# PSUM bank assignment, waits, stores and split of the last slice in the closing groups (q = 29, 30, 31) of the residual kernel

A Trainium2 kernel in raw Bass, reviewed for correctness before it was run.

## The reference

~~~python
import numpy as np
import jax
import jax.numpy as jnp
def _softmax(x, axis=-1):
    return jax.nn.softmax(x, axis=axis)
def _gelu(x):
    return jax.nn.gelu(x, approximate=True)
def _silu(x):
    return jax.nn.silu(x)
def _sigmoid(x):
    return jax.nn.sigmoid(x)
def _layernorm(x, axis=-1, eps=1e-05):
    m = jnp.mean(x, axis=axis, keepdims=True)
    v = jnp.var(x, axis=axis, keepdims=True)
    return (x - m) / jnp.sqrt(v + eps)
def _scatter_add(tgt, idx, src, axis=0):
    return tgt.at[idx].add(src)
def _segment_sum(src, seg, n):
    return jax.ops.segment_sum(src, seg, n)
kernel_name = 'mk_cond_resid_d4_seqx_r4_5d671f'
def setup_inputs(seed: int=0):
    np.random.seed(seed)
    _w = jnp.asarray
    def _rec_inputs():
        import jax
        import jax.numpy as jnp
        _rk = jax.random.key(seed)
        x = -0.000125 + 0.9999 * jax.random.normal(jax.random.fold_in(_rk, 1), (128, 64, 1024), jnp.float32)
        _lenS = 64 - jax.random.randint(jax.random.fold_in(_rk, 7), (128,), 0, max(1, 64 // 4) + 1, jnp.int32)
        _lenS2 = 64 - jax.random.randint(jax.random.fold_in(_rk, 8), (128,), 0, max(1, 64 // 4) + 1, jnp.int32)
        cond_128 = 0.0061147 + 1.02565 * jax.random.normal(jax.random.fold_in(_rk, 11), (128, 128), jnp.float32)
        fside_S_0 = -0.022604 + 0.987366 * jax.random.normal(jax.random.fold_in(_rk, 12), (64,), jnp.float32)
        return (x, cond_128, fside_S_0)
    x, cond_128, fside_S_0 = _rec_inputs()
    def _L0_cond_setup():
        import jax, jax.numpy as jnp
        import numpy as np
        from jax import lax
        N, C_IN, L = (32, 64, 1024)
        C_OUT, K, GROUPS = (64, 9, 4)
        C_DIM, PAD, STRIDE = (128, 4, 1)
        key = jax.random.key(seed)
        k1, k2, k3, k4, k5 = jax.random.split(key, 5)
        x = jax.random.normal(k1, (N, C_IN, L), dtype=jnp.float32)
        c = jax.random.normal(k2, (N, C_DIM), dtype=jnp.float32)
        weight = jax.random.normal(k3, (C_OUT, C_IN // GROUPS, K), dtype=jnp.float32)
        c_weight = jax.random.normal(k4, (C_OUT, C_DIM), dtype=jnp.float32)
        bias = jax.random.normal(k5, (C_OUT,), dtype=jnp.float32)
        return {'x': x, 'c': c, 'weight': weight, 'c_weight': c_weight, 'bias': bias}
    _L0_cond_all = _L0_cond_setup()
    _L0_cond_in = {k: v for k, v in _L0_cond_all.items() if k in ('weight', 'c_weight')}
    del _L0_cond_all
    def _L1_cond_setup():
        import jax, jax.numpy as jnp
        import numpy as np
        K = 8
        T = 1.0
        D_EMBD = 128
        IN_C = 64
        OUT_C = 64
        BS = 32
        H = 1024
        HID = 128
        key = jax.random.key(seed)
        ks = jax.random.split(key, 10)
        s = lambda fan_in: 1.0 / np.sqrt(fan_in)
        return {'x': jax.random.normal(ks[0], (BS, IN_C, H), dtype=jnp.float32), 'embedding': jax.random.normal(ks[1], (BS, D_EMBD), dtype=jnp.float32), 'W0': jax.random.normal(ks[2], (D_EMBD, HID), dtype=jnp.float32) * s(D_EMBD), 'b0': jnp.zeros((HID,), dtype=jnp.float32), 'W1': jax.random.normal(ks[3], (HID, HID), dtype=jnp.float32) * s(HID), 'b1': jnp.zeros((HID,), dtype=jnp.float32), 'W2': jax.random.normal(ks[4], (HID, K), dtype=jnp.float32) * s(HID), 'b2': jnp.zeros((K,), dtype=jnp.float32), 'weight': jax.random.normal(ks[5], (K, OUT_C, IN_C, 1), dtype=jnp.float32) * s(IN_C), 'bias_k': jax.random.normal(ks[6], (K, OUT_C), dtype=jnp.float32) * 0.1}
    _L1_cond_all = _L1_cond_setup()
    _L1_cond_in = {k: v for k, v in _L1_cond_all.items() if k in ('W0', 'b0', 'W1', 'b1', 'W2', 'b2', 'weight', 'bias_k')}
    del _L1_cond_all
    def _L2_cond_setup():
        import jax, jax.numpy as jnp
        import numpy as np
        K = 8
        T = 1.0
        D_EMBD = 128
        IN_C = 64
        OUT_C = 64
        BS = 32
        H = 1024
        HID = 128
        key = jax.random.key(seed)
        ks = jax.random.split(key, 10)
        s = lambda fan_in: 1.0 / np.sqrt(fan_in)
        return {'x': jax.random.normal(ks[0], (BS, IN_C, H), dtype=jnp.float32), 'embedding': jax.random.normal(ks[1], (BS, D_EMBD), dtype=jnp.float32), 'W0': jax.random.normal(ks[2], (D_EMBD, HID), dtype=jnp.float32) * s(D_EMBD), 'b0': jnp.zeros((HID,), dtype=jnp.float32), 'W1': jax.random.normal(ks[3], (HID, HID), dtype=jnp.float32) * s(HID), 'b1': jnp.zeros((HID,), dtype=jnp.float32), 'W2': jax.random.normal(ks[4], (HID, K), dtype=jnp.float32) * s(HID), 'b2': jnp.zeros((K,), dtype=jnp.float32), 'weight': jax.random.normal(ks[5], (K, OUT_C, IN_C, 1), dtype=jnp.float32) * s(IN_C), 'bias_k': jax.random.normal(ks[6], (K, OUT_C), dtype=jnp.float32) * 0.1}
    _L2_cond_all = _L2_cond_setup()
    _L2_cond_in = {k: v for k, v in _L2_cond_all.items() if k in ('W0', 'b0', 'W1', 'b1', 'W2', 'b2', 'weight', 'bias_k')}
    del _L2_cond_all
    def _L3_cond_setup():
        import jax, jax.numpy as jnp
        import numpy as np
        K = 8
        T = 1.0
        D_EMBD = 128
        IN_C = 64
        OUT_C = 64
        BS = 32
        H = 1024
        HID = 128
        key = jax.random.key(seed)
        ks = jax.random.split(key, 10)
        s = lambda fan_in: 1.0 / np.sqrt(fan_in)
        return {'x': jax.random.normal(ks[0], (BS, IN_C, H), dtype=jnp.float32), 'embedding': jax.random.normal(ks[1], (BS, D_EMBD), dtype=jnp.float32), 'W0': jax.random.normal(ks[2], (D_EMBD, HID), dtype=jnp.float32) * s(D_EMBD), 'b0': jnp.zeros((HID,), dtype=jnp.float32), 'W1': jax.random.normal(ks[3], (HID, HID), dtype=jnp.float32) * s(HID), 'b1': jnp.zeros((HID,), dtype=jnp.float32), 'W2': jax.random.normal(ks[4], (HID, K), dtype=jnp.float32) * s(HID), 'b2': jnp.zeros((K,), dtype=jnp.float32), 'weight': jax.random.normal(ks[5], (K, OUT_C, IN_C, 1), dtype=jnp.float32) * s(IN_C), 'bias_k': jax.random.normal(ks[6], (K, OUT_C), dtype=jnp.float32) * 0.1}
    _L3_cond_all = _L3_cond_setup()
    _L3_cond_in = {k: v for k, v in _L3_cond_all.items() if k in ('W0', 'b0', 'W1', 'b1', 'W2', 'b2', 'weight', 'bias_k')}
    del _L3_cond_all
    return {'x': x, 'cond_128': cond_128, 'fside_S_0': fside_S_0, 'L0_cond_weight': _L0_cond_in['weight'], 'L0_cond_c_weight': _L0_cond_in['c_weight'], 'L1_cond_W0': _L1_cond_in['W0'], 'L1_cond_b0': _L1_cond_in['b0'], 'L1_cond_W1': _L1_cond_in['W1'], 'L1_cond_b1': _L1_cond_in['b1'], 'L1_cond_W2': _L1_cond_in['W2'], 'L1_cond_b2': _L1_cond_in['b2'], 'L1_cond_weight': _L1_cond_in['weight'], 'L1_cond_bias_k': _L1_cond_in['bias_k'], 'L2_cond_W0': _L2_cond_in['W0'], 'L2_cond_b0': _L2_cond_in['b0'], 'L2_cond_W1': _L2_cond_in['W1'], 'L2_cond_b1': _L2_cond_in['b1'], 'L2_cond_W2': _L2_cond_in['W2'], 'L2_cond_b2': _L2_cond_in['b2'], 'L2_cond_weight': _L2_cond_in['weight'], 'L2_cond_bias_k': _L2_cond_in['bias_k'], 'L3_cond_W0': _L3_cond_in['W0'], 'L3_cond_b0': _L3_cond_in['b0'], 'L3_cond_W1': _L3_cond_in['W1'], 'L3_cond_b1': _L3_cond_in['b1'], 'L3_cond_W2': _L3_cond_in['W2'], 'L3_cond_b2': _L3_cond_in['b2'], 'L3_cond_weight': _L3_cond_in['weight'], 'L3_cond_bias_k': _L3_cond_in['bias_k']}
def reference(x, cond_128, fside_S_0, L0_cond_weight, L0_cond_c_weight, L1_cond_W0, L1_cond_b0, L1_cond_W1, L1_cond_b1, L1_cond_W2, L1_cond_b2, L1_cond_weight, L1_cond_bias_k, L2_cond_W0, L2_cond_b0, L2_cond_W1, L2_cond_b1, L2_cond_W2, L2_cond_b2, L2_cond_weight, L2_cond_bias_k, L3_cond_W0, L3_cond_b0, L3_cond_W1, L3_cond_b1, L3_cond_W2, L3_cond_b2, L3_cond_weight, L3_cond_bias_k):
    import jax
    import jax.numpy as jnp
    def _L0_cond_ref(x, c, weight, c_weight, bias):
        import jax, jax.numpy as jnp
        import numpy as np
        from jax import lax
        N, C_IN, L = (32, 64, 1024)
        C_OUT, K, GROUPS = (64, 9, 4)
        C_DIM, PAD, STRIDE = (128, 4, 1)
        out = lax.conv_general_dilated(x, weight, window_strides=(STRIDE,), padding=[(PAD, PAD)], dimension_numbers=('NCH', 'OIH', 'NCH'), feature_group_count=GROUPS)
        ctx = jnp.einsum('nd,od->no', c, c_weight)
        out = out + ctx[:, :, None] + bias[None, :, None]
        return out
    def _L1_cond_ref(x, embedding, W0, b0, W1, b1, W2, b2, weight, bias_k):
        import jax, jax.numpy as jnp
        import numpy as np
        K = 8
        T = 1.0
        D_EMBD = 128
        IN_C = 64
        OUT_C = 64
        BS = 32
        H = 1024
        HID = 128
        h = jax.nn.gelu(embedding @ W0 + b0, approximate=False)
        h = jax.nn.gelu(h @ W1 + b1, approximate=False)
        att = jax.nn.softmax((h @ W2 + b2) / T, axis=-1)
        agg_w = jnp.einsum('bk,koi->boi', att, weight[..., 0])
        agg_b = att @ bias_k
        out = jnp.einsum('boi,bih->boh', agg_w, x) + agg_b[:, :, None]
        return out
    def _L2_cond_ref(x, embedding, W0, b0, W1, b1, W2, b2, weight, bias_k):
        import jax, jax.numpy as jnp
        import numpy as np
        K = 8
        T = 1.0
        D_EMBD = 128
        IN_C = 64
        OUT_C = 64
        BS = 32
        H = 1024
        HID = 128
        h = jax.nn.gelu(embedding @ W0 + b0, approximate=False)
        h = jax.nn.gelu(h @ W1 + b1, approximate=False)
        att = jax.nn.softmax((h @ W2 + b2) / T, axis=-1)
        agg_w = jnp.einsum('bk,koi->boi', att, weight[..., 0])
        agg_b = att @ bias_k
        out = jnp.einsum('boi,bih->boh', agg_w, x) + agg_b[:, :, None]
        return out
    def _L3_cond_ref(x, embedding, W0, b0, W1, b1, W2, b2, weight, bias_k):
        import jax, jax.numpy as jnp
        import numpy as np
        K = 8
        T = 1.0
        D_EMBD = 128
        IN_C = 64
        OUT_C = 64
        BS = 32
        H = 1024
        HID = 128
        h = jax.nn.gelu(embedding @ W0 + b0, approximate=False)
        h = jax.nn.gelu(h @ W1 + b1, approximate=False)
        att = jax.nn.softmax((h @ W2 + b2) / T, axis=-1)
        agg_w = jnp.einsum('bk,koi->boi', att, weight[..., 0])
        agg_b = att @ bias_k
        out = jnp.einsum('boi,bih->boh', agg_w, x) + agg_b[:, :, None]
        return out
    x = x + _L0_cond_ref(x, cond_128, L0_cond_weight, L0_cond_c_weight, fside_S_0)
    x = x + _L1_cond_ref(x, cond_128, L1_cond_W0, L1_cond_b0, L1_cond_W1, L1_cond_b1, L1_cond_W2, L1_cond_b2, L1_cond_weight, L1_cond_bias_k)
    x = x + _L2_cond_ref(x, cond_128, L2_cond_W0, L2_cond_b0, L2_cond_W1, L2_cond_b1, L2_cond_W2, L2_cond_b2, L2_cond_weight, L2_cond_bias_k)
    x = x + _L3_cond_ref(x, cond_128, L3_cond_W0, L3_cond_b0, L3_cond_W1, L3_cond_b1, L3_cond_W2, L3_cond_b2, L3_cond_weight, L3_cond_bias_k)
    return x
_drawn_inputs = setup_inputs
def setup_inputs(seed=0):
    import zlib
    import numpy as np
    out = dict(_drawn_inputs(seed))
    spreads = {'L1_cond_b0': (0.0, 0.705),
     'L1_cond_b1': (0.0, 0.497),
     'L1_cond_b2': (0.0, 0.397),
     'L2_cond_b0': (0.0, 0.752),
     'L2_cond_b1': (0.0, 0.412),
     'L2_cond_b2': (0.0, 0.511),
     'L3_cond_b0': (0.0, 0.622),
     'L3_cond_b1': (0.0, 0.424),
     'L3_cond_b2': (0.0, 0.319)}
    factors = {'L1_cond_bias_k': 33.013, 'L2_cond_bias_k': 33.839, 'L3_cond_bias_k': 38.737}
    for name, (base, spread) in spreads.items():
        noise = np.random.default_rng([zlib.crc32(name.encode()), seed]).standard_normal(out[name].shape)
        drawn = base * np.exp(spread * noise) if base else spread * noise
        out[name] = jnp.asarray(drawn.astype(out[name].dtype))
    for name, factor in factors.items():
        out[name] = (out[name] * factor).astype(out[name].dtype)
    return out
~~~

## The kernel before

This version passed the check below.

Parts that the change does not touch are left out, as marked.

~~~python
from contextlib import ExitStack
import numpy as np
import concourse.bass as bass
from concourse import mybir
F32 = mybir.dt.float32
F32R = mybir.dt.float32r
ALU = mybir.AluOpType
ACT = mybir.ActivationFunctionType
AX_X = mybir.AxisListType.X
B, C, L = 128, 64, 1024
G, CG = 4, 16
TAPS, PAD = 9, 4
PH = 8
J = L // PH
QP = PH // 2
JX = J + 1
S = 4
NQ = B // S
PR = S // 2
D = 128
K = 8
NL = 3
N = S * J
NH = C // 2
NG = 4
TG = NH // NG
NT = 2
NTAB = NT * TG
ACT_TAKES = (0, 2, 4, 6, 8, 10, 12, 14)
RS = 4
OWN = 2
CB = 8
RUN = C * C // CB
LQ = K // 2
def pair_row(l):
    return l // 2 + RS * (l % 2)
NET = dict(cond=B, w0=NL * D, b01=2 * NL, cw=C, fcol=1, w1=NL * D, w2=NL * K)
FIRST = NET["cond"] + NET["w0"] + NET["b01"]
EARLY = dict(net=sum(NET.values()), mixrow=NL * K * C, pair1=CB * 128, pair2=LQ * C, vadd=C)
ROW = dict(frow=C, b2=NL * K)
TOEP = dict(toep=2 * G * 128, eye_tap=2 * 128)
def columns(tile, widths):
    out, at = {}, 0
    for name, n in widths.items():
        out[name] = tile[:, at:at + n]
        at += n
    return out
def cond_resid_kernel(nc, x_h, net_h, kept_h, row_h, toep_h, mixrow_h, pairs_h, own_h, out_h):
    with ExitStack() as ctx:
        def sb(name, shape, dt=F32):
            return ctx.enter_context(nc.sbuf_tensor(name, shape, dt))
        def sem(name):
            return ctx.enter_context(nc.semaphore(name))
        bank = [ctx.enter_context(nc.psum_tensor(f"bank{i}", [128, 512], F32)) for i in range(8)]
        conv_ps, mix_ps = bank[0:4], bank[4:6]
        comp_ps = bank[6:8]
        def mix_bank(q, s):
            if isinstance(q, int) and q == NQ - 2:
                return conv_ps[s]
            if isinstance(q, int) and q == NQ - 1:
                return (mix_ps[0], mix_ps[1], comp_ps[0], comp_ps[1])[s]
            return mix_ps[s % 2]
        def result(q, par, s):
            if isinstance(q, int) and q == NQ - 1:
                return x_sb[:, 0].rearrange("p g s j -> p (g s j)")[:, s * QP * J:(s + 1) * QP * J]
            return out_sb[:, par, s, :]
        hid1_bank, hid2_bank = (bank[4], bank[6], bank[7]), bank[1:4]
        prod_bank = (bank[0], bank[6], bank[7], bank[5])
        t_bank = (bank[4], bank[6], bank[7], bank[2], bank[3])
        TB = len(t_bank)
        table = [sb(f"table{n}", [128, B // 2, 2, NH]) for n in range(NT)]
        early_sb = sb("early", [128, sum(EARLY.values())])
        early = columns(early_sb, EARLY)
        net, vadd = early["net"], early["vadd"]
        mixrow = early["mixrow"][0:C + 1].rearrange("p (n m) -> p n m", n=NL)
        at = EARLY["net"] + EARLY["mixrow"]
        pairs = early_sb[:, at:at + EARLY["pair1"] + EARLY["pair2"]]
        pair1 = early["pair1"].rearrange("j (c n) -> j c n", c=CB)
        pair2 = early["pair2"]
        ident = sb("ident", [128, 128])
        row = sb("row", [1, sum(ROW.values())])
        part = columns(net, NET)
        cond, cw = part["cond"], part["cw"]
        w0, w1, w2 = (part[n].rearrange("p (n m) -> p n m", n=NL) for n in ("w0", "w1", "w2"))
        b01 = part["b01"].rearrange("p (t n) -> p t n", t=2)
        fcol = part["fcol"][0:C, :]
        frow, b2 = columns(row, ROW).values()
        toep_hi = sb("toep_hi", [128, 2, G, 128], F32R)
        toep_lo = sb("toep_lo", [128, 2, G, 128], F32R)
        ybuf = sb("ybuf", [128, 2, 3, S * QP * J], F32R)
        blank = sb("blank", [128, 128])
        ones = sb("ones", [1, B])
        top = sb("top", [B, NL])
        expo = sb("expo", [B, NL, K])
        total = sb("total", [B, NL])
# ... lines 96 to 104 left out
        vdup = sb("vdup", [B, G, 2, CG])
        beta = sb("beta", [128, B])
        x_sb = sb("x_sb", [128, 2, G, S, JX])
        x_hi = sb("x_hi", [128, 2, G, S, JX], F32R)
        x_lo = sb("x_lo", [128, 2, G, S, JX], F32R)
        conv_sb = sb("conv_sb", [128, 2, G, N])
        out_sb = sb("out_sb", [128, 2, S, QP * J])
        mrow = [table[1][:].rearrange("p b h c -> p (b h c)"), out_sb[:].rearrange("p q s n -> p (q s n)")]
        y_sb, y_hi, y_lo = (ybuf[:, :, t].rearrange("p r (h s j) -> p r h s j", h=QP, s=S) for t in range(3))
        y_sb = y_sb.bitcast(F32)
        prod = conv_sb[:, 1].rearrange("p g n -> p (g n)").rearrange("p (l c k) -> p l c k", l=LQ, k=C)
# ... lines 116 to 120 left out
        a21_dup = sb("a21_dup", [128, 2, PR, 2, C])
        mix_hi = sb("mix_hi", [128, 2, S, 128], F32R)
        mix_lo = sb("mix_lo", [128, 2, S, 128], F32R)
        net0_in, net_in, kept_in, toep_in, pairs_in, mixrow_in = (
            sem(n) for n in ("net0_in", "net_in", "kept_in", "toep_in", "pairs_in", "mixrow_in"))
# ... lines 126 to 129 left out
        x_in = [sem("x_in0"), sem("x_in1")]
        stored = [sem("stored0"), sem("stored1")]
        blank_set = sem("blank_set")
        ones_set, toep_set, zeros_set = sem("ones_set"), sem("toep_set"), sem("zeros_set")
# ... lines 134 to 140 left out
        toep_hi_set, toep_lo_set = sem("toep_hi_set"), sem("toep_lo_set")
        xhi_set, xlo_set, conv_done, conv_out = (sem(n) for n in ("xhi_set", "xlo_set", "conv_done", "conv_out"))
        moved = [sem("moved0"), sem("moved1")]
        yhi_set, ylo_set = sem("yhi_set"), sem("ylo_set")
        yhi_first = sem("yhi_first")
        mix_zero = sem("mix_zero")
        comp_in, comp_done = sem("comp_in"), sem("comp_done")
        mixhi_set, mixlo_set = sem("mixhi_set"), sem("mixlo_set")
        mix_done, out_act, out_dve = sem("mix_done"), sem("out_act"), sem("out_dve")
        def act_banks(t):
            return sum(u in ACT_TAKES for u in range(t))
        def dve_banks(t):
            return t - act_banks(t)
        def table_part(t):
            n, c = divmod(t, TG)
            return (table[n][:, :, :, NG * c:NG * c + NG].rearrange("m p h i -> m (p h) i"),
                    t_bank[t % TB][:, :].rearrange("m (i b) -> m b i", i=NG))
        PEEL = 4
        MATS = 8
        def phase_part(t, par, r):
            rows = slice(C * r, C * r + C)
            return (t[rows, par].rearrange("p s (g r o) -> p (s g) r o", g=G, r=2)[:, :, r, :],
                    comp_ps[par][rows, 0:S * C].rearrange("p (a o) -> p a o", o=CG))
        def wait(eng, s, value):
            if not isinstance(value, int) or value > 0:
                eng.wait_ge(s, value)
        block = ctx.enter_context(nc.Block())
        @block.sync
        def _(sp):
            def load(q, par):
                sp.dma_start(x_sb[:, par].rearrange("p g s j -> p (g s j)"),
                             x_h[bass.ds(q * 128, 128), :]).then_inc(x_in[par], 16)
            def store(q, par):
                sp.wait_ge(out_dve, q + 1)
                sp.wait_ge(out_act, 3 * q + 3)
                sp.dma_start(out_h[bass.ds(q * 128, 128), :],
                             out_sb[:, par].rearrange("p s n -> p (s n)")).then_inc(stored[par], 16)
            def move(q, par, g):
                if g == 0:
                    wait(sp, ylo_set, 2 * q - 2)
                sp.wait_ge(conv_out, 4 * q + g + 1)
                sp.dma_start(y_sb[g::G, par].rearrange("p h s j -> p h (s j)"),
                             conv_sb[:, par, g, :]).then_inc(moved[par], 16)
# ... lines 184 to 193 left out
            sp.dma_start(mrow[1][OWN:RS * 2 * K:RS], own_h[K + 1:3 * K + 1]).then_inc(rows21_in, 16)
            at = OWN + RS * 2 * K
            sp.dma_start(mrow[1][at:at + 1].rearrange("o (c n) -> o c n", c=16),
                         own_h[3 * K + 1:].rearrange("o (c n) -> o c n", c=16)).then_inc(rows21_in, 16)
            sp.dma_start(mixrow, mixrow_h).then_inc(mixrow_in, 16)
            sp.wait_ge(pprod_act, 2)
            sp.wait_ge(pprod_dve, 2)
            for l in range(LQ):
                sp.dma_start(mrow[1][pair_row(l)::2 * RS].rearrange("m (a n) -> m a n", a=CB),
                             prod[:, l].rearrange("p c k -> p (c k)")).then_inc(rows21_in, 16)
            sp.wait_ge(toep_lo_set, 1)
            load(1, 1)
            sp.wait_ge(xhi_set, 1)
            sp.wait_ge(xlo_set, 1)
            load(2, 0)
            for g in range(G):
                move(0, 0, g)
            def step(q, par):
                if not isinstance(q, int) or q + 2 < NQ:
                    sp.wait_ge(xhi_set, q + 1)
                    sp.wait_ge(xlo_set, q + 1)
                    load(q + 2, par)
                move(q, par, 0)
                if not isinstance(q, int) or q >= 3:
                    store(q - 3, 1 - par)
                for g in range(1, G):
                    move(q, par, g)
            for q in range(1, PEEL):
                step(q, q % 2)
            with sp.Fori(PEEL // 2, NQ // 2 - 1) as it:
                step(2 * it, 0)
                step(2 * it + 1, 1)
            step(NQ - 2, 0)
            step(NQ - 1, 1)
            store(NQ - 3, 1)
            def store_part(q, par, s):
                if s % 2 == 0:
                    sp.wait_ge(out_act, 3 * q + s // 2 + 1)
                elif s == 3 and q < NQ - 1:
                    sp.wait_ge(out_act, 3 * q + 3)
                else:
                    sp.wait_ge(out_dve, q + 1 + s // 2)
                rows = slice(q * 128, q * 128 + 128)
                sp.dma_start(out_h[rows, s * QP * J:(s + 1) * QP * J], result(q, par, s)).then_inc(stored[par], 16)
            for s in (0, 2, 3, 1):
                store_part(NQ - 2, 0, s)
            for s in range(S):
                store_part(NQ - 1, 1, s)
            sp.wait_ge(stored[0], 16 * (NQ // 2 - 1 + S))
            sp.wait_ge(stored[1], 16 * (NQ // 2 - 1 + S))
        @block.gpsimd
        def _(pool):
            nc.gpsimd.memset(mrow[0], 0.0).then_inc(rows3_zero, 1)
            pool.wait_ge(rows3_zero, 1)
            nc.gpsimd.memset(ones[:], 1.0).then_inc(ones_set, 1)
            nc.gpsimd.memset(vcol[:], 1.0).then_inc(ones_set, 1)
            nc.gpsimd.memset(coef_all, 0.0).then_inc(coef_zero, 1)
            pool.wait_ge(coef_zero, 1)
            for t, at in enumerate((RS * K, OWN + RS * 2 * K)):
                nc.gpsimd.memset(coef[:, t, at:at + 1], 1.0).then_inc(coef_zero, 1)
            nc.gpsimd.memset(a3_diag[:], 0.0).then_inc(zeros_set, 1)
            nc.gpsimd.memset(mix_hi[:].bitcast(F32), 0.0).then_inc(mix_zero, 1)
            nc.gpsimd.memset(mix_lo[:].bitcast(F32), 0.0).then_inc(mix_zero, 1)
            def resid_mats(q, par):
                wait(pool, comp_done, q - 1)
                here = bass.ds(PR * q, PR)
                for h in range(2):
                    rows = slice(C * h, C * h + C)
                    for e in range(2):
                        wait(pool, comp_in, MATS * q + 2 * h + e)
                        nc.gpsimd.tensor_copy(a3_diag[rows, par, :, C * h + NH * e:C * h + NH * e + NH],
                                              table[0][C * e:C * e + C, here, h, :]).then_inc(comp_in, 1)
            def pair_mats(q, par):
                here = bass.ds(PR * q, PR)
                for h in range(2):
                    rows = slice(C * h, C * h + C)
                    for e in range(2):
                        pool.wait_ge(comp_in, MATS * q + 4 + 2 * h + e)
                        nc.gpsimd.tensor_copy(a21_dup[rows, par, :, :, NH * e:NH * e + NH],
                                              table[1][C * e:C * e + C, here, h, :].unsqueeze(2).to_broadcast(
                                                  [C, PR, 2, NH])).then_inc(comp_in, 1)
            def tables_full(t):
                pool.wait_ge(tab_act, act_banks(t))
                pool.wait_ge(tab_dve, dve_banks(t))
# ... lines 278 to 284 left out
                pair_mats(q, q % 2)
            with pool.Fori(PEEL // 2, NQ // 2) as it:
                for par in range(2):
                    resid_mats(2 * it + par, par)
                    pair_mats(2 * it + par, par)
        @block.tensor
        def _(pe):
            mm = nc.tensor.matmul
            def conv(q, par, g, banks=G):
                if g == 0:
                    pe.wait_ge(xhi_set, q + 1)
                    pe.wait_ge(xlo_set, q + 1)
                wait(pe, conv_out, 4 * q + g + 1 - banks)
                o = conv_ps[g % banks][:, :].rearrange("p (s j) -> p s j", s=S)
                for i, (w, v) in enumerate(((toep_hi, x_hi), (toep_lo, x_hi), (toep_hi, x_lo))):
                    for d in range(2):
                        last = mm(o, w[:, d, g, :], v[:, par, g, :, d:d + J], start=i + d == 0, stop=i + d == 3)
                last.then_inc(conv_done, 1)
            def compose(q, par):
                pe.wait_ge(comp_in, MATS * q + MATS)
                wait(pe, mixlo_set, 2 * (q - 1))
                for pr in range(PR):
                    last = mm(comp_ps[par][:, 128 * pr:128 * pr + 128],
                              a21_dup[:, par, pr].rearrange("p r c -> p (r c)"), a3_diag[:, par, pr, :],
                              start=True, stop=True)
                last.then_inc(comp_done, 1)
            def mix(q, par, s):
                if s == 0:
                    pe.wait_ge(*((yhi_first, 1) if isinstance(q, int) and q == NQ - 1 else (yhi_set, 2 * q + 1)))
                    pe.wait_ge(ylo_set, 2 * q + 1)
                    pe.wait_ge(mixlo_set, 2 * q + 2)
                if s == S // 2:
                    pe.wait_ge(yhi_set, 2 * q + (1 if isinstance(q, int) and q == NQ - 1 else 2))
                    pe.wait_ge(ylo_set, 2 * q + 2)
                if isinstance(q, int) and q == NQ - 2:
                    pe.wait_ge(conv_out, 4 * (NQ - 1) + s + 1)
                elif isinstance(q, int) and q == NQ - 1 and s < 2:
                    pe.wait_ge(out_act, 3 * (NQ - 3) + s + 2)
                elif isinstance(q, int) and q == NQ - 1:
                    pe.wait_ge(mixlo_set, 2 * (NQ - 3 + s))
                elif s == 3:
                    pe.wait_ge(out_dve, q + 1)
                else:
                    wait(pe, out_act, 3 * q + s - 1)
                m_hi, m_lo = mix_hi[:, par, s, :], mix_lo[:, par, s, :]
                v_hi, v_lo = y_hi[:, par, :, s, :], y_lo[:, par, :, s, :]
                o = mix_bank(q, s)[:, :].rearrange("p (h j) -> p h j", h=QP)
                mm(o, m_hi, v_hi, start=True, stop=False)
                mm(o, m_lo, v_hi, start=False, stop=False)
                mm(o, m_hi, v_lo, start=False, stop=True).then_inc(mix_done, 1)
            def stream(n):
                for _ in range(n):
                    mm(bank[0][:, 0:128], blank[:], blank[:], start=True, stop=True)
            pe.wait_ge(blank_set, 1)
            stream(5)
            pe.wait_ge(net0_in, 16)
            for n in range(NL):
                mm(hid1_bank[n][:, 0:B], w0[:, n, :], cond, start=True, stop=True).then_inc(hid1_ps, 1)
            def pair_products(g):
                if g == 0:
                    pe.wait_ge(pairs_in, 16)
                if g in (1, 2):
                    pe.wait_ge(hid1_set, g + 1)
                for c in range(2):
                    last = mm(prod_bank[g][:, LQ * C * c:LQ * C * c + LQ * C], pair1[:, 2 * g + c, :], pair2,
                              start=True, stop=True)
                last.then_inc(pprod_ps, 1)
            pe.wait_ge(net_in, 32)
            for n in range(NL):
                pe.wait_ge(hid1_set, n + 1)
                mm(hid2_bank[n][:, 0:B], w1[:, n, :], hid1[:, n, :], start=True, stop=True).then_inc(hid2_ps, 1)
            stream(1)
            pe.wait_ge(ones_set, 2)
            logits = bank[4][:, 0:NL * K]
            mm(logits, ones[:], b2, start=True, stop=False)
            for n in range(NL):
                pe.wait_ge(hid2_set, n + 1)
                mm(logits[:, K * n:K * n + K], hid2[:, n, :], w2[:, n, :], start=False,
                   stop=n == NL - 1).then_inc(logit_ps, 1)
            stream(3)
# ... lines 365 to 372 left out
            def bias_products(n):
# ... lines 374 to 377 left out
                else:
                    pe.wait_ge(vcol_set, n)
                mm(bank[5][:, :], vcol[:], mixrow[:, n, :], start=True, stop=True).then_inc(prod_ps, 1)
            def bias_turn(n):
                pe.wait_ge(vrow_set, n + 1)
                nc.tensor.transpose(bank[5][0:C, 0:B], vrow[:], ident[:]).then_inc(vcol_ps, 1)
            def tables(t):
# ... lines 385 to 399 left out
                for i in range(NG):
                    at = 2 * C * (NG * c + i)
                    last = mm(t_bank[t % TB][:, B * i:B * i + B], mrow[n][:, at:at + 2 * C], coef_t[:, n, :],
                              start=True, stop=True)
                last.then_inc(tab_ps, 1)
            tables(0)
            mm(bank[1][:, 0:C], cond, cw, start=True, stop=False)
            mm(bank[1][:, 0:C], ones[:], frow, start=False, stop=True).then_inc(c0_ps, 1)
            mm(bank[2][0:C, 0:B], cw, cond, start=True, stop=True).then_inc(c0_ps, 1)
            tables(1)
            tables(2)
# ... lines 411 to 430 left out
            pe.wait_ge(tab_act, act_banks(NTAB))
            pe.wait_ge(tab_dve, dve_banks(NTAB))
            conv(1, 1, 1, banks=2)
            conv(1, 1, 2)
            compose(0, 0)
            conv(1, 1, 3)
            pe.wait_ge(vrow_set, NL)
            nc.tensor.transpose(bank[5][:, 0:B], vdup[:].rearrange("b g r o -> b (g r o)"),
                                ident[:]).then_inc(vcol_ps, 1)
            def step(q, par):
                for g in range(G):
                    conv(q, par, g)
                    if isinstance(q, int) and q == 2 and g == 1:
                        pe.wait_ge(vcol_set, NL)
                    mix(q - 2, par, g)
                    if g == 1:
                        compose(q - 1, 1 - par)
            step(2, 0)
            step(3, 1)
            with pe.Fori(PEEL // 2, NQ // 2 - 1) as it:
                step(2 * it, 0)
                step(2 * it + 1, 1)
            step(NQ - 2, 0)
            conv(NQ - 1, 1, 0)
            conv(NQ - 1, 1, 1)
            compose(NQ - 2, 0)
            conv(NQ - 1, 1, 2)
            conv(NQ - 1, 1, 3)
            mix(NQ - 3, 1, 0)
            compose(NQ - 1, 1)
            for s in range(1, S):
                mix(NQ - 3, 1, s)
            for s in range(S):
                mix(NQ - 2, 0, s)
            for s in range(S):
                mix(NQ - 1, 1, s)
        @block.scalar
        def _(act):
            def x_high(q, it, par):
                act.wait_ge(x_in[par], 16 * it + 16)
                wait(act, conv_done, 4 * q - 4)
                nc.scalar.activation(x_hi[:, par].rearrange("p g s j -> p (g s j)"),
                                     x_sb[:, par].rearrange("p g s j -> p (g s j)"), ACT.Copy).then_inc(xhi_set, 1)
            def conv_copy(q, it, par, g, banks=G):
                act.wait_ge(conv_done, 4 * q + g + 1)
                if g == 0:
                    wait(act, moved[par], 16 * G * it)
                nc.scalar.activation(conv_sb[:, par, g, :], conv_ps[g % banks][:, :], ACT.Copy).then_inc(conv_out, 1)
            def y_high(q, it, par):
                act.wait_ge(moved[par], 16 * G * it + 16 * G)
                nc.scalar.activation(y_hi[:, par].rearrange("p h s j -> p (h s j)"),
                                     y_sb[:, par].rearrange("p h s j -> p (h s j)"), ACT.Copy).then_inc(yhi_set, 2)
            def mix_high(q, par):
                act.wait_ge(comp_done, q + 1)
                wait(act, mix_done, 4 * q - 4)
                if isinstance(q, int) and q < 2:
                    act.wait_ge(mix_zero, 2)
                for r in range(2):
                    hi, src = phase_part(mix_hi, par, r)
                    nc.scalar.activation(hi, src, ACT.Copy).then_inc(mixhi_set, 1)
            def finish(q, it, par, s):
                act.wait_ge(mix_done, 4 * q + s + 1)
                if s == 0 and not (isinstance(q, int) and q == NQ - 1):
                    wait(act, stored[par], 16 * it)
                nc.scalar.activation(result(q, par, s), mix_bank(q, s)[:, :], ACT.Identity,
                                     bias=beta[:, bass.ds(S * q + s, 1)]).then_inc(out_act, 1)
            for n in range(NL):
                act.wait_ge(hid1_ps, n + 1)
                nc.scalar.activation(hid1[:, n, :], hid1_bank[n][:, 0:B], ACT.Gelu,
                                     bias=b01[:, 0, n:n + 1]).then_inc(hid1_set, 1)
            for n in range(NL):
                act.wait_ge(hid2_ps, n + 1)
                nc.scalar.activation(hid2[:, n, :], hid2_bank[n][:, 0:B], ACT.Gelu,
                                     bias=b01[:, 1, n:n + 1]).then_inc(hid2_set, 1)
            act.wait_ge(centred, 1)
            nc.scalar.activation(expo[:], expo[:], ACT.Exp).then_inc(exp_set, 1)
            def product_copy(g):
                act.wait_ge(pprod_ps, g + 1)
                nc.scalar.activation(prod[:, :, 2 * g:2 * g + 2, :],
                                     prod_bank[g][:, :].rearrange("p (c l k) -> p l c k", c=2, l=LQ),
                                     ACT.Copy).then_inc(pprod_act, 1)
            def vcol_copy(n):
                act.wait_ge(vcol_ps, n + 1)
                nc.scalar.activation(vcol[0:C, :], bank[5][0:C, 0:B], ACT.Copy).then_inc(vcol_set, 1)
            def table_bank(t):
                act.wait_ge(tab_ps, t + 1)
                dst, src = table_part(t)
                nc.scalar.activation(dst, src, ACT.Copy).then_inc(tab_act, 1)
            product_copy(0)
            product_copy(1)
            act.wait_ge(toep_set, 1)
            nc.scalar.activation(toep_hi[:].rearrange("p d g m -> p (d g m)"), toep,
                                 ACT.Copy).then_inc(toep_hi_set, 1)
# ... lines 524 to 543 left out
            conv_copy(1, 0, 1, 3)
            act.wait_ge(vcol_ps, NL)
            nc.scalar.activation(beta[:], bank[5][:, 0:B], ACT.Copy).then_inc(vcol_set, 1)
            act.wait_ge(vcol_set, NL)
            def step(q, it, par, it_next):
                if not isinstance(q, int) or q + 1 < NQ:
                    x_high(q + 1, it_next, 1 - par)
                if not isinstance(q, int) or q > 2:
                    finish(q - 3, 0, 1 - par, 3)
                conv_copy(q, it, par, 0)
                finish(q - 2, it - 1, par, 0)
                conv_copy(q, it, par, 1)
                conv_copy(q, it, par, 2)
                mix_high(q - 1, 1 - par)
                finish(q - 2, it - 1, par, 2)
                conv_copy(q, it, par, 3)
            step(2, 1, 0, 1)
            step(3, 1, 1, 2)
            with act.Fori(PEEL // 2, NQ // 2 - 1) as it:
                step(2 * it, it, 0, it)
                step(2 * it + 1, it, 1, it + 1)
            step(NQ - 2, NQ // 2 - 1, 0, NQ // 2 - 1)
            finish(NQ - 4, 0, 0, 3)
            conv_copy(NQ - 1, NQ // 2 - 1, 1, 0)
            conv_copy(NQ - 1, NQ // 2 - 1, 1, 1)
            mix_high(NQ - 2, 0)
            conv_copy(NQ - 1, NQ // 2 - 1, 1, 2)
            conv_copy(NQ - 1, NQ // 2 - 1, 1, 3)
            finish(NQ - 3, NQ // 2 - 2, 1, 0)
            finish(NQ - 3, NQ // 2 - 2, 1, 2)
            act.wait_ge(mix_done, 4 * (NQ - 2))
            mix_high(NQ - 1, 1)
            finish(NQ - 3, NQ // 2 - 2, 1, 3)
            act.wait_ge(moved[1], 16 * G * (NQ // 2))
            nc.scalar.activation(y_hi[:, 1, :, S // 2:, :], y_sb[:, 1, :, S // 2:, :], ACT.Copy).then_inc(yhi_set, 1)
            finish(NQ - 2, NQ // 2 - 1, 0, 0)
            finish(NQ - 2, NQ // 2 - 1, 0, 2)
            finish(NQ - 2, NQ // 2 - 1, 0, 3)
            finish(NQ - 1, NQ // 2 - 1, 1, 0)
            finish(NQ - 1, NQ // 2 - 1, 1, 2)
        @block.vector
        def _(dve):
            def x_low(q, par):
                dve.wait_ge(xhi_set, q + 1)
                wait(dve, conv_done, 4 * q - 4)
                nc.vector.tensor_tensor(x_lo[:, par].rearrange("p g s j -> p (g s j)"),
                                        x_sb[:, par].rearrange("p g s j -> p (g s j)"),
                                        x_hi[:, par].rearrange("p g s j -> p (g s j)").bitcast(F32),
                                        ALU.subtract).then_inc(xlo_set, 1)
            def y_half(t, par, h):
                return t[:, par, :, S // 2 * h:S // 2 * h + S // 2, :]
            def y_high(q, it, par, h):
                if h == 0:
                    dve.wait_ge(moved[par], 16 * G * it + 16 * G)
                    wait(dve, mix_done, 4 * q - 4)
                nc.vector.tensor_copy(y_half(y_hi, par, h), y_half(y_sb, par, h)).then_inc(yhi_set, 1)
            def y_low(q, par, h):
                dve.wait_ge(yhi_set, 2 * q + h + 1)
                nc.vector.tensor_tensor(y_half(y_lo, par, h), y_half(y_sb, par, h),
                                        y_half(y_hi, par, h).bitcast(F32), ALU.subtract).then_inc(ylo_set, 1)
            def mix_low(q, par):
                if isinstance(q, int) and q < 2:
                    dve.wait_ge(mix_zero, 2)
                for r in range(2):
                    dve.wait_ge(mixhi_set, 2 * q + r + 1)
                    hi, src = phase_part(mix_hi, par, r)
                    lo, _ = phase_part(mix_lo, par, r)
                    nc.vector.tensor_tensor(lo, src, hi.bitcast(F32), ALU.subtract).then_inc(mixlo_set, 1)
            def finish(q, it, par, s):
                dve.wait_ge(mix_done, 4 * q + s + 1)
                if s == 1 and not (isinstance(q, int) and q == NQ - 1):
                    wait(dve, stored[par], 16 * it)
                nc.vector.tensor_scalar(result(q, par, s), mix_bank(q, s)[:, :],
                                        beta[:, bass.ds(S * q + s, 1)], None, ALU.add).then_inc(out_dve, 1)
            def bias_sum(n):
                dve.wait_ge(prod_ps, n + 1)
# ... lines 620 to 626 left out
                nc.vector.tensor_reduce(vadd, terms.rearrange("b k c -> b c k"), AX_X,
                                        ALU.add).then_inc(bias_chain, 1)
                dve.wait_ge(bias_chain, 3 * n + 2)
                nc.vector.tensor_tensor(vrow[:], vrow[:], vadd, ALU.add).then_inc(bias_chain, 1)
                dve.wait_ge(bias_chain, 3 * n + 3)
                if n < NL - 1:
# ... lines 633 to 644 left out
            dve.wait_ge(exp_set, 1)
            nc.vector.tensor_reduce(total[:], expo[:], AX_X, ALU.add).then_inc(softmax_chain, 1)
            dve.wait_ge(softmax_chain, 2)
            nc.vector.reciprocal(recip[:], total[:]).then_inc(softmax_chain, 1)
# ... lines 649 to 675 left out
            eyes = eye_tap.rearrange("p (d o m) -> p d o m", d=2, o=1)
            nc.vector.tensor_tensor(taps, taps, eyes.to_broadcast([128, 2, G, 128]), ALU.add).then_inc(toep_set, 1)
            dve.wait_ge(c0_ps, 2)
            nc.vector.tensor_copy(vrow[:], bank[1][:, 0:C]).then_inc(c0_set, 1)
            dve.wait_ge(ones_set, 2)
            nc.vector.tensor_scalar(vcol[0:C, :], bank[2][0:C, 0:B], fcol, None, ALU.add).then_inc(c0_set, 1)
            table_bank(1)
            dve.wait_ge(toep_hi_set, 1)
# ... lines 684 to 688 left out
            table_bank(5)
            bias_sum(0)
            table_bank(7)
            bias_sum(1)
            x_low(1, 1)
            table_bank(9)
            bias_sum(2)
            for t in (11, 13, 15):
                table_bank(t)
            x_low(2, 0)
            y_low(0, 0, 0)
            y_low(0, 0, 1)
            mix_low(0, 0)
            dve.wait_ge(vcol_set, NL)
            def step(q, it, par, it_prev):
                if not isinstance(q, int) or q + 1 < NQ:
                    x_low(q + 1, 1 - par)
                y_high(q - 1, it_prev, 1 - par, 0)
                finish(q - 2, it - 1, par, 1)
                y_low(q - 1, 1 - par, 0)
                mix_low(q - 1, 1 - par)
                y_high(q - 1, it_prev, 1 - par, 1)
                y_low(q - 1, 1 - par, 1)
            step(2, 1, 0, 0)
            step(3, 1, 1, 1)
            with dve.Fori(PEEL // 2, NQ // 2 - 1) as it:
                step(2 * it, it, 0, it - 1)
                step(2 * it + 1, it, 1, it)
            step(NQ - 2, NQ // 2 - 1, 0, NQ // 2 - 2)
            for h in range(2):
                y_high(NQ - 2, NQ // 2 - 1, 0, h)
                y_low(NQ - 2, 0, h)
            mix_low(NQ - 2, 0)
            finish(NQ - 3, NQ // 2 - 2, 1, 1)
            mix_low(NQ - 1, 1)
            dve.wait_ge(moved[1], 16 * G * (NQ // 2))
            nc.vector.tensor_copy(y_half(y_hi, 1, 0), y_half(y_sb, 1, 0)).then_inc(yhi_first, 1)
            dve.wait_ge(yhi_first, 1)
            nc.vector.tensor_tensor(y_half(y_lo, 1, 0), y_half(y_sb, 1, 0), y_half(y_hi, 1, 0).bitcast(F32),
                                    ALU.subtract).then_inc(ylo_set, 1)
            dve.wait_ge(yhi_set, 2 * NQ - 1)
            nc.vector.tensor_tensor(y_half(y_lo, 1, 1), y_half(y_sb, 1, 1), y_half(y_hi, 1, 1).bitcast(F32),
                                    ALU.subtract).then_inc(ylo_set, 1)
            finish(NQ - 2, NQ // 2 - 1, 0, 1)
            finish(NQ - 1, NQ // 2 - 1, 1, 1)
            finish(NQ - 1, NQ // 2 - 1, 1, 3)
def toeplitz(weight):
    w = weight.reshape(G, CG, CG, TAPS)
    out = np.zeros((CG, PH, 2, G, 2, CG, QP), weight.dtype)
    for p in range(PH):
        for n in range(PH):
            for d in range(2):
                tap = p + PH * d - n
                if 0 <= tap < TAPS:
                    out[:, p, d, :, n % 2, :, n // 2] = w[:, :, :, tap].transpose(2, 0, 1)
    return out.reshape(128, 2, G, 128)
def kernel(**inputs):
    import concourse.bacc as bacc
    from concourse.bass_utils import run_bass_kernel_spmd
    a = {k: np.asarray(v) for k, v in inputs.items()}
    f = np.float32
    mixes = [f"L{n}_cond_" for n in (1, 2, 3)]
    x = np.pad(a["x"], ((0, 0), (0, 0), (PAD, PH - PAD)))
    x = x.reshape(NQ, S, G, CG, JX, PH).transpose(0, 3, 5, 2, 1, 4).reshape(NQ * 128, G * S * JX)
    eye_tap = np.zeros((CG, PH, 2, 2, CG, QP), f)
    for c in range(CG):
        for n in range(PH):
            d, p = divmod(n + PAD, PH)
            eye_tap[c, p, d, n % 2, c, n // 2] = 1
    eye = np.eye(C, dtype=f)
    at = np.arange(C).reshape(G, CG).T.reshape(C)
    def table_rows(w):
        return w.reshape(-1, C, 2, NH).transpose(0, 3, 2, 1).reshape(-1, C * C)
    def pack(parts, widths):
        parts = [np.asarray(parts[n]).reshape(-1, w) for n, w in widths.items()]
        rows = max(len(p) for p in parts)
        return np.concatenate([np.pad(p, ((0, rows - len(p)), (0, 0))) for p in parts], 1)
    ws = [a[p + "weight"].reshape(K, C, C) for p in mixes]
    net = {
        "cond": a["cond_128"].T,
# ... lines 769 to 782 left out
    arrays = {
# ... lines 784 to 788 left out
        "mixrow": np.concatenate([np.stack([w.transpose(2, 0, 1).reshape(C, K * C) for w in ws], 1),
                                  biask[None]]),
        "pairs": pairs,
        "own": np.concatenate([table_rows(ws[2].transpose(0, 2, 1)), table_rows(eye[None]),
                               table_rows(ws[0][:, :, at]), table_rows(ws[1][:, :, at]), table_rows(eye[None, :, at])]),
    }
    nc = bacc.Bacc("TRN2", target_bir_lowering=False, num_devices=1)
    sent, args = {}, []
    for name, v in arrays.items():
        v = np.ascontiguousarray(v)
        sent[f"in_{name}"] = v
        args.append(nc.dram_tensor(f"in_{name}", v.shape, mybir.dt.from_np(v.dtype), kind="ExternalInput").ap())
    args.append(nc.dram_tensor("out", (NQ * 128, S * QP * J), F32, kind="ExternalOutput").ap())
    cond_resid_kernel(nc, *args)
    got = run_bass_kernel_spmd(nc, [sent], core_ids=[0]).results[0]["out"]
    return got.reshape(NQ, G, 2, CG, S, QP, J).transpose(0, 4, 1, 3, 6, 5, 2).reshape(B, C, L)
~~~

## The change

The drain of the software pipeline is shortened. The last three groups rotate over the convolution, mix and composition banks, so that `mix(NQ - 3)` no longer waits for its own first two banks to be evacuated. The last slice of group 31 is cut into two half-width products in two banks, which VectorE and ScalarE finish in parallel. Group 29 is stored slice by slice, and VectorE prepares the first half of the last y operand before `mix_low(NQ - 1, 1)`.

~~~diff
--- before.py
+++ after.py
@@ -54,12 +54,14 @@
         bank = [ctx.enter_context(nc.psum_tensor(f"bank{i}", [128, 512], F32)) for i in range(8)]
         conv_ps, mix_ps = bank[0:4], bank[4:6]
         comp_ps = bank[6:8]
         def mix_bank(q, s):
+            if isinstance(q, int) and q == NQ - 3:
+                return (mix_ps[0], mix_ps[1], conv_ps[0], conv_ps[1])[s]
             if isinstance(q, int) and q == NQ - 2:
-                return conv_ps[s]
+                return (conv_ps[2], conv_ps[3], mix_ps[0], mix_ps[1])[s]
             if isinstance(q, int) and q == NQ - 1:
-                return (mix_ps[0], mix_ps[1], comp_ps[0], comp_ps[1])[s]
+                return (conv_ps[0], conv_ps[1], comp_ps[0], comp_ps[1])[s]
             return mix_ps[s % 2]
         def result(q, par, s):
             if isinstance(q, int) and q == NQ - 1:
                 return x_sb[:, 0].rearrange("p g s j -> p (g s j)")[:, s * QP * J:(s + 1) * QP * J]
@@ -224,24 +226,27 @@
                 step(2 * it, 0)
                 step(2 * it + 1, 1)
             step(NQ - 2, 0)
             step(NQ - 1, 1)
-            store(NQ - 3, 1)
             def store_part(q, par, s):
                 if s % 2 == 0:
                     sp.wait_ge(out_act, 3 * q + s // 2 + 1)
-                elif s == 3 and q < NQ - 1:
+                elif s == 3:
                     sp.wait_ge(out_act, 3 * q + 3)
                 else:
-                    sp.wait_ge(out_dve, q + 1 + s // 2)
+                    sp.wait_ge(out_dve, q + 1)
+                if s == 3 and q == NQ - 1:
+                    sp.wait_ge(out_dve, q + 2)
                 rows = slice(q * 128, q * 128 + 128)
                 sp.dma_start(out_h[rows, s * QP * J:(s + 1) * QP * J], result(q, par, s)).then_inc(stored[par], 16)
+            for s in range(S):
+                store_part(NQ - 3, 1, s)
             for s in (0, 2, 3, 1):
                 store_part(NQ - 2, 0, s)
             for s in range(S):
                 store_part(NQ - 1, 1, s)
             sp.wait_ge(stored[0], 16 * (NQ // 2 - 1 + S))
-            sp.wait_ge(stored[1], 16 * (NQ // 2 - 1 + S))
+            sp.wait_ge(stored[1], 16 * (NQ // 2 - 2 + 2 * S))
         @block.gpsimd
         def _(pool):
             nc.gpsimd.memset(mrow[0], 0.0).then_inc(rows3_zero, 1)
             pool.wait_ge(rows3_zero, 1)
@@ -315,10 +320,16 @@
                     pe.wait_ge(mixlo_set, 2 * q + 2)
                 if s == S // 2:
                     pe.wait_ge(yhi_set, 2 * q + (1 if isinstance(q, int) and q == NQ - 1 else 2))
                     pe.wait_ge(ylo_set, 2 * q + 2)
-                if isinstance(q, int) and q == NQ - 2:
-                    pe.wait_ge(conv_out, 4 * (NQ - 1) + s + 1)
+                if isinstance(q, int) and q == NQ - 3 and s > 1:
+                    pe.wait_ge(conv_out, 4 * (NQ - 1) + s - 1)
+                elif isinstance(q, int) and q == NQ - 2 and s < 2:
+                    pe.wait_ge(conv_out, 4 * (NQ - 1) + s + 3)
+                elif isinstance(q, int) and q == NQ - 2 and s == 2:
+                    pe.wait_ge(out_act, 3 * (NQ - 3) + 1)
+                elif isinstance(q, int) and q == NQ - 2:
+                    pe.wait_ge(out_dve, NQ - 2)
                 elif isinstance(q, int) and q == NQ - 1 and s < 2:
                     pe.wait_ge(out_act, 3 * (NQ - 3) + s + 2)
                 elif isinstance(q, int) and q == NQ - 1:
                     pe.wait_ge(mixlo_set, 2 * (NQ - 3 + s))
@@ -461,10 +472,18 @@
             for s in range(1, S):
                 mix(NQ - 3, 1, s)
             for s in range(S):
                 mix(NQ - 2, 0, s)
-            for s in range(S):
+            for s in range(S - 1):
                 mix(NQ - 1, 1, s)
+            pe.wait_ge(mixlo_set, 2 * NQ)
+            pe.wait_ge(out_act, 3 * (NQ - 2) + 1)
+            for o, h in ((comp_ps[1], 0), (conv_ps[2], QP // 2)):
+                o = o[:, 0:QP // 2 * J].rearrange("p (h j) -> p h j", h=QP // 2)
+                v_hi, v_lo = (t[:, 1, h:h + QP // 2, S - 1, :] for t in (y_hi, y_lo))
+                mm(o, mix_hi[:, 1, S - 1, :], v_hi, start=True, stop=False)
+                mm(o, mix_lo[:, 1, S - 1, :], v_hi, start=False, stop=False)
+                mm(o, mix_hi[:, 1, S - 1, :], v_lo, start=False, stop=True).then_inc(mix_done, 1)
         @block.scalar
         def _(act):
             def x_high(q, it, par):
                 act.wait_ge(x_in[par], 16 * it + 16)
@@ -580,8 +599,12 @@
             finish(NQ - 2, NQ // 2 - 1, 0, 2)
             finish(NQ - 2, NQ // 2 - 1, 0, 3)
             finish(NQ - 1, NQ // 2 - 1, 1, 0)
             finish(NQ - 1, NQ // 2 - 1, 1, 2)
+            act.wait_ge(mix_done, 4 * NQ + 1)
+            half = QP // 2 * J
+            nc.scalar.activation(result(NQ - 1, 1, 3)[:, half:], conv_ps[2][:, 0:half], ACT.Identity,
+                                 bias=beta[:, S * NQ - 1:S * NQ]).then_inc(out_act, 1)
         @block.vector
         def _(dve):
             def x_low(q, par):
                 dve.wait_ge(xhi_set, q + 1)
@@ -719,20 +742,23 @@
                 y_high(NQ - 2, NQ // 2 - 1, 0, h)
                 y_low(NQ - 2, 0, h)
             mix_low(NQ - 2, 0)
             finish(NQ - 3, NQ // 2 - 2, 1, 1)
-            mix_low(NQ - 1, 1)
             dve.wait_ge(moved[1], 16 * G * (NQ // 2))
             nc.vector.tensor_copy(y_half(y_hi, 1, 0), y_half(y_sb, 1, 0)).then_inc(yhi_first, 1)
             dve.wait_ge(yhi_first, 1)
             nc.vector.tensor_tensor(y_half(y_lo, 1, 0), y_half(y_sb, 1, 0), y_half(y_hi, 1, 0).bitcast(F32),
                                     ALU.subtract).then_inc(ylo_set, 1)
+            mix_low(NQ - 1, 1)
             dve.wait_ge(yhi_set, 2 * NQ - 1)
             nc.vector.tensor_tensor(y_half(y_lo, 1, 1), y_half(y_sb, 1, 1), y_half(y_hi, 1, 1).bitcast(F32),
                                     ALU.subtract).then_inc(ylo_set, 1)
             finish(NQ - 2, NQ // 2 - 1, 0, 1)
             finish(NQ - 1, NQ // 2 - 1, 1, 1)
-            finish(NQ - 1, NQ // 2 - 1, 1, 3)
+            dve.wait_ge(mix_done, 4 * NQ)
+            half = QP // 2 * J
+            nc.vector.tensor_scalar(result(NQ - 1, 1, 3)[:, 0:half], comp_ps[1][:, 0:half],
+                                    beta[:, S * NQ - 1:S * NQ], None, ALU.add).then_inc(out_dve, 1)
 def toeplitz(weight):
     w = weight.reshape(G, CG, CG, TAPS)
     out = np.zeros((CG, PH, 2, G, 2, CG, QP), weight.dtype)
     for p in range(PH):
~~~

## The check

The check is the build for the chip, then a run in the instruction-level simulator with its race detector on. The run must end, and the outputs must be finite and agree with the reference within bounds. The ways it can end:

A. it passes
B. a data race: two accesses to the same memory (SBUF, PSUM or DRAM) that nothing orders, a PSUM bank conflict among them
C. a semaphore race: a wait that different increments can meet, or an increment or clear that is not ordered with a wait and can change what the wait sees
D. deadlock or hang: instructions wait on each other for ever, whether the build finds the cycle, the simulator stops, or the run times out
E. NaN or inf turns up in an output or on the way
F. wrong values: finite, but they differ from the reference by more than the check allows
G. a read of memory that was never written or still holds another tile's data, or an access out of bounds
H. the build refuses the kernel: no space, an operand or instruction that the hardware rules do not allow, or a check of the builder such as low-precision accumulation
I. the chip stops the program with an error

## The review, before the run

Numbers used: NQ = 32, S = 4, G = 4, J = 128. The special groups are q = 29, 30, 31.

**PSUM banks.** By the PSUM page of the Trainium skill, two engines must not meet in one bank and quadrant, so each reuse needs an ordered reader.
- `mix(29,0)` and `mix(29,1)` wait for `out_act` 86 and 87, which are `finish(28,2)` and `finish(28,3)`. Safe.
- `mix(29,2)` and `mix(29,3)` write conv_ps[0] and conv_ps[1] after `conv_out` 125 and 126, the copies of conv 31 parts 0 and 1. Safe.
- `mix(30,0)` and `mix(30,1)` wait for `conv_out` 127 and 128. `mix(30,2)` waits for `out_act` 88 and `mix(30,3)` for `out_dve` 30. Each is the last reader of its bank.
- `mix(31,0)` and `mix(31,1)` wait for `out_act` 89 and 90. `mix(31,2)` needs `mixlo_set` 62, which frees comp_ps[0].
- The split slice waits for `mixlo_set` 64 (comp_ps[1]) and `out_act` 91 (conv_ps[2]). Safe.

**Split slice.** Each half is h 0:2 or 2:4 times 128 columns, so 256 columns, and the result halves `0:half` and `half:` match. `mix_done` ends at 129; VectorE waits for 128 and ScalarE for 129. `out_act` ends at 96 and `out_dve` at 33. `store_part(31,1,3)` waits for both. Each half opens its own bank with `start=True`.

**Stores.** Whole stores cover q = 0..28, of which 14 are odd. Adding 4 + 4 parts gives 22, which equals `NQ // 2 - 2 + 2 * S`. `store_part(29,1,0)` is issued only after `finish(29,0)` has seen `stored[1]` at 224, so VectorE's wait for 224 cannot be met by a later store.

**Moved `mix_low(31)`.** The first-half writes of `y_hi[:,1]` and `y_lo[:,1]` now follow only `finish(29,1)`, that is `mix_done` 118. That covers slices 0 and 1, and `mix(29,2)` and `mix(29,3)` read slices 2 and 3, so the elements are disjoint. No cycle: `mix_high(31)` needs `mix_done` 120 and `comp_done` 32, and neither depends on the moved call.

**`yhi_set`, the least trusted place.** Two engines increment it in the tail. VectorE raises it to 61 and 62 in `y_high(30, h)`. ScalarE then adds one with `y_hi[:, 1, :, S // 2:, :]`, meant to be the 63rd. The count means something only if ScalarE's increment comes after both of VectorE's.

In the old code it did. ScalarE waits `act.wait_ge(mix_done, 4 * (NQ - 2))`, i.e. `mix(29,3)`. That product waited `pe.wait_ge(out_dve, q + 1)` = 30, i.e. `finish(29,1)`, which VectorE runs after `y_high(30, 0)` and `y_high(30, 1)`.

The new branch replaces that wait for `mix(29,3)` with `conv_out` 126, a ScalarE increment. The remaining paths into ScalarE's copy are these:
- `mix(29,*)` needs `ylo_set` 60, `yhi_set` 60 and `mixlo_set` 60, all from group 29.
- `compose(31,1)` needs `mixlo_set` 60.
- `moved[1]` 1024 needs `move(31)`, which needs `ylo_set` 60, `conv_out` 125 to 128, `out_dve` 29 and `out_act` 87.

None of them reaches past `y_low(29,1)` on VectorE. ScalarE's increment is therefore unordered with VectorE's two for group 30. The wait for 61 in `y_low(30,0,0)`, the wait for 62 in `y_low(30,0,1)`, and the wait for 61 in `mix(30,0)` can each be met by the ScalarE increment in place of a VectorE one. `y_hi[:, 0]` could then be read before its copy has landed. The VectorE page of the Trainium skill says program order alone does not protect a read after a write on one engine, so the same-engine waits matter too.

In simulated time VectorE probably gets there first, because the moves of group 31 come late. The values would then be right, and only an ordering check would object. The separate `yhi_first` semaphore shows that the count of `yhi_set` was meant to stay ordered.

**Numerics.** The same products run in the same order of accumulation, so no change is expected.

Chances: A 18%, B 8%, C 68%, D 2%, E 0.5%, F 1.5%, G 0.5%, H 1%, I 0.5%.

Forecast: C

## The result

The version failed with a semaphore race.

~~~text
SemaphoreRace: Activation (I-1503) increments semaphore 152:yhi_set from 62 to 63 and is not ordered after DVE (I-1778)'s wait for it >= 61, which can be met by DVE (I-1776) (incremented it to 61) and also by this update: on hardware the wait may pass after either.
~~~

## The repair

A later version passed the same check. Against the failing version:

~~~diff
--- before.py
+++ after.py
@@ -138,19 +138,19 @@
         logit_ps, centred, exp_set, att_set = sem("logit_ps"), sem("centred"), sem("exp_set"), sem("att_set")
         softmax_chain, bias_chain = sem("softmax_chain"), sem("bias_chain")
         coef_t_ps, coef_t_set = sem("coef_t_ps"), sem("coef_t_set")
         prod_ps, vrow_set, vcol_ps, vcol_set = sem("prod_ps"), sem("vrow_set"), sem("vcol_ps"), sem("vcol_set")
         tab_ps, tab_act, tab_dve = sem("tab_ps"), sem("tab_act"), sem("tab_dve")
         toep_hi_set, toep_lo_set = sem("toep_hi_set"), sem("toep_lo_set")
         xhi_set, xlo_set, conv_done, conv_out = (sem(n) for n in ("xhi_set", "xlo_set", "conv_done", "conv_out"))
         moved = [sem("moved0"), sem("moved1")]
         yhi_set, ylo_set = sem("yhi_set"), sem("ylo_set")
-        yhi_first = sem("yhi_first")
+        yhi_first, yhi_last = sem("yhi_first"), sem("yhi_last")
         mix_zero = sem("mix_zero")
         comp_in, comp_done = sem("comp_in"), sem("comp_done")
         mixhi_set, mixlo_set = sem("mixhi_set"), sem("mixlo_set")
         mix_done, out_act, out_dve = sem("mix_done"), sem("out_act"), sem("out_dve")
         def act_banks(t):
             return sum(u in ACT_TAKES for u in range(t))
         def dve_banks(t):
             return t - act_banks(t)
         def table_part(t):
@@ -313,19 +313,19 @@
                               a21_dup[:, par, pr].rearrange("p r c -> p (r c)"), a3_diag[:, par, pr, :],
                               start=True, stop=True)
                 last.then_inc(comp_done, 1)
             def mix(q, par, s):
                 if s == 0:
                     pe.wait_ge(*((yhi_first, 1) if isinstance(q, int) and q == NQ - 1 else (yhi_set, 2 * q + 1)))
                     pe.wait_ge(ylo_set, 2 * q + 1)
                     pe.wait_ge(mixlo_set, 2 * q + 2)
                 if s == S // 2:
-                    pe.wait_ge(yhi_set, 2 * q + (1 if isinstance(q, int) and q == NQ - 1 else 2))
+                    pe.wait_ge(*((yhi_last, 1) if isinstance(q, int) and q == NQ - 1 else (yhi_set, 2 * q + 2)))
                     pe.wait_ge(ylo_set, 2 * q + 2)
                 if isinstance(q, int) and q == NQ - 3 and s > 1:
                     pe.wait_ge(conv_out, 4 * (NQ - 1) + s - 1)
                 elif isinstance(q, int) and q == NQ - 2 and s < 2:
                     pe.wait_ge(conv_out, 4 * (NQ - 1) + s + 3)
                 elif isinstance(q, int) and q == NQ - 2 and s == 2:
                     pe.wait_ge(out_act, 3 * (NQ - 3) + 1)
                 elif isinstance(q, int) and q == NQ - 2:
                     pe.wait_ge(out_dve, NQ - 2)
@@ -588,19 +588,19 @@
             mix_high(NQ - 2, 0)
             conv_copy(NQ - 1, NQ // 2 - 1, 1, 2)
             conv_copy(NQ - 1, NQ // 2 - 1, 1, 3)
             finish(NQ - 3, NQ // 2 - 2, 1, 0)
             finish(NQ - 3, NQ // 2 - 2, 1, 2)
             act.wait_ge(mix_done, 4 * (NQ - 2))
             mix_high(NQ - 1, 1)
             finish(NQ - 3, NQ // 2 - 2, 1, 3)
             act.wait_ge(moved[1], 16 * G * (NQ // 2))
-            nc.scalar.activation(y_hi[:, 1, :, S // 2:, :], y_sb[:, 1, :, S // 2:, :], ACT.Copy).then_inc(yhi_set, 1)
+            nc.scalar.activation(y_hi[:, 1, :, S // 2:, :], y_sb[:, 1, :, S // 2:, :], ACT.Copy).then_inc(yhi_last, 1)
             finish(NQ - 2, NQ // 2 - 1, 0, 0)
             finish(NQ - 2, NQ // 2 - 1, 0, 2)
             finish(NQ - 2, NQ // 2 - 1, 0, 3)
             finish(NQ - 1, NQ // 2 - 1, 1, 0)
             finish(NQ - 1, NQ // 2 - 1, 1, 2)
             act.wait_ge(mix_done, 4 * NQ + 1)
             half = QP // 2 * J
             nc.scalar.activation(result(NQ - 1, 1, 3)[:, half:], conv_ps[2][:, 0:half], ACT.Identity,
                                  bias=beta[:, S * NQ - 1:S * NQ]).then_inc(out_act, 1)
@@ -743,19 +743,19 @@
                 y_low(NQ - 2, 0, h)
             mix_low(NQ - 2, 0)
             finish(NQ - 3, NQ // 2 - 2, 1, 1)
             dve.wait_ge(moved[1], 16 * G * (NQ // 2))
             nc.vector.tensor_copy(y_half(y_hi, 1, 0), y_half(y_sb, 1, 0)).then_inc(yhi_first, 1)
             dve.wait_ge(yhi_first, 1)
             nc.vector.tensor_tensor(y_half(y_lo, 1, 0), y_half(y_sb, 1, 0), y_half(y_hi, 1, 0).bitcast(F32),
                                     ALU.subtract).then_inc(ylo_set, 1)
             mix_low(NQ - 1, 1)
-            dve.wait_ge(yhi_set, 2 * NQ - 1)
+            dve.wait_ge(yhi_last, 1)
             nc.vector.tensor_tensor(y_half(y_lo, 1, 1), y_half(y_sb, 1, 1), y_half(y_hi, 1, 1).bitcast(F32),
                                     ALU.subtract).then_inc(ylo_set, 1)
             finish(NQ - 2, NQ // 2 - 1, 0, 1)
             finish(NQ - 1, NQ // 2 - 1, 1, 1)
             dve.wait_ge(mix_done, 4 * NQ)
             half = QP // 2 * J
             nc.vector.tensor_scalar(result(NQ - 1, 1, 3)[:, 0:half], comp_ps[1][:, 0:half],
                                     beta[:, S * NQ - 1:S * NQ], None, ALU.add).then_inc(out_dve, 1)
 def toeplitz(weight):
~~~

## Which parts matter

Each of these was run through the same check:

- only the part of the repair at lines 147 to 147 (from `yhi_first = sem("yhi_first")`) of the failing version: failed with a semaphore race, as before
- the repair without its part at lines 322 to 322 (from `pe.wait_ge(yhi_set, 2 * q + (1 if isinstance(q, int) and q == NQ - 1 e`) of the failing version: deadlocked ("DeadlockException: Deadlock detected! / simulate(): machine quiescent with 8 timeline(s) still parked — deadlock: /   core 0 I-1165: parked on SemWait { wait: SyncWait { sync_type: semaphore, id: 152, ant_name: Some("yhi_set"), wait_mode: sem_ge_imm, wait_value: Some(63), wait_reg: None }, receive_overhead_ns: 12 }")
- the repair without its part at lines 597 to 597 (from `nc.scalar.activation(y_hi[:, 1, :, S // 2:, :], y_sb[:, 1, :, S // 2:,`) of the failing version: failed with a semaphore race, as before
- the repair without its part at lines 752 to 752 (from `dve.wait_ge(yhi_set, 2 * NQ - 1)`) of the failing version: deadlocked ("DeadlockException: Deadlock detected! / simulate(): machine quiescent with 8 timeline(s) still parked — deadlock: /   core 0 I-1165: parked on SemWait { wait: SyncWait { sync_type: semaphore, id: 153, ant_name: Some("ylo_set"), wait_mode: sem_ge_imm, wait_value: Some(64), wait_reg: None }, receive_overhead_ns: 12 }")

## Why

**The fault.** In the closing groups `yhi_set` has two incrementing engines, and the change removed the chain that ordered them. For group 30, `y_high` on VectorE raises it to 61 and 62. ScalarE then adds one with `nc.scalar.activation(y_hi[:, 1, :, S // 2:, :], y_sb[:, 1, :, S // 2:, :], ACT.Copy).then_inc(yhi_set, 1)`, the intended step from 62 to 63.

VectorE's wait in `y_low(30, 0, 0)`, `dve.wait_ge(yhi_set, 2 * q + h + 1)`, asks for 2·30 + 0 + 1 = 61. These counts match the message. The wait for 61 is met by VectorE's own `y_high(30, h=0)`, but ScalarE's increment can meet it as well.

**Why it was ordered before.** ScalarE first waits `act.wait_ge(mix_done, 4 * (NQ - 2))` = 120, which is `mix(29, 3)`. In the old code that product took the branch `pe.wait_ge(out_dve, q + 1)` = 30, which is `finish(29, 1)`. VectorE runs `finish(29, 1)` after both halves of `y_high` and `y_low` for group 30. So ScalarE's increment came after VectorE's two increments and after VectorE's waits for 61 and 62.

**What broke it.** The new branch `pe.wait_ge(conv_out, 4 * (NQ - 1) + s - 1)` makes `mix(29, 3)` wait for 126 on a ScalarE semaphore instead. That is correct for the new bank `conv_ps[1]`, but the old wait had also ordered the count.

The paths left to ScalarE's copy are `ylo_set` 60, `yhi_set` 60, `mixlo_set` 60, the compose of group 31 and `moved[1]` at 1024, behind which stand `out_dve` 29 and, through the convolutions of group 31, `xlo_set` 32. They reach VectorE no later than `y_low(29, 1)`, which comes before either `y_high` of group 30.

**The repair.** ScalarE's copy now increments `yhi_last`, and the two waits for that copy name `yhi_last`. No ScalarE increment in the closing groups is then left that could meet the waits for 61 and 62. This cures the ambiguity and does not merely silence the check. The old ordering is not restored, and the passing version shows that this check does not need it.

**What the runs decide.**
- The declaration alone still races, because nothing uses the new name.
- Without the ScalarE line (597) it races as before, so moving that increment removes the fault.
- Without the PE line (322) it deadlocks. In `mix(31, 2)` PE waits for `yhi_set` 63. The ScalarE copy that used to supply 63 now raises `yhi_last`, so `yhi_set` stays at 62.
- Without the VectorE line (752) it deadlocks. On VectorE the wait for `yhi_set` 63 stands before the subtraction that raises `ylo_set` to 64. VectorE never passes it, and PE, later in the data flow at `mix(31, 2)`, parks on `ylo_set` 64.

Lines 322 and 752 therefore follow the moved increment; they do not remove the race by themselves.

**Kept.** The repair leaves the bank rotation with its new waits, the split last slice, the sliced stores and the moved `mix_low(NQ - 1, 1)` as they were, and that version passes.

**Not settled.** Putting a wait for `out_dve` 30 back in front of `mix(29, 3)` should restore the old order, at the cost of the overlap (not run). The effect of moving `mix_low(NQ - 1, 1)` alone was not run.

## On a chip

It could do harm on a chip if ScalarE's increment came first: `y_low` for group 30 could pass its wait before VectorE's copy into `y_hi` had landed, and the VectorE page of the Trainium skill records stale reads on one engine when no semaphore stands between. In the simulated run VectorE was first, since the message has ScalarE going from 62 to 63. Nothing shown settles whether ScalarE would ever overtake on hardware.

## The review in hindsight

The review forecast C and named the semaphore, the engine and the wait that the tool reported. The deciding step was asking what the removed wait had ordered besides its bank: it followed `mix_done` 120 back to `pe.wait_ge(out_dve, q + 1)` = 30 and on to `finish(29,1)`. It then listed the remaining paths into ScalarE's copy and found that none goes past `y_low(29,1)`; it left out `xlo_set` 32 behind the convolutions of group 31, which VectorE raises earlier still. It also rightly expected VectorE to be first in simulated time, leaving only the ordering check to object.

One statement was looser than the code. It said the waits in `y_low` and `mix(30,0)` "can each be met by the ScalarE increment" without adding that `mix(30,0)` also waits for `ylo_set` 61. VectorE raises that only after its own `y_low`, so PE has a second guard, and the direct exposure is VectorE's read of `y_hi` in `y_low`. The forecast did not depend on this.

## What to carry to other kernels

When a wait is replaced because a buffer or bank has moved, list everything the old wait ordered, including the increments of counting semaphores further along the chain. Where two engines increment one semaphore, check for each lower wait that the other engine's increment is ordered after that wait, or after the increments the wait is meant to count. A semaphore of its own for the second engine removes the doubt over which engine met the count, but not the need to check whatever else the old wait ordered. Check too that every waiter for that increment moves with it: here the runs with one waiter left behind deadlocked.
